# A change to a kernel

A Trainium2 kernel in raw Bass. Each change is traced through the code before it is run; then its result is given, and at the end why.

## The inputs

From the reference program:

~~~python
kernel_name = 'mk_early_fusion_d1_tok_img2048_r4_1f2298'
~~~

The reference program's inputs, by name, type and shape:

~~~text
x: float32 [8, 256, 64, 2]
txt: float32 [8, 128, 512]
L0_tok_log_dt: float32 [256]
L0_tok_log_w_real: float32 [256, 64]
L0_tok_w_imag: float32 [256, 64]
L0_attn_W_to_kv: float32 [128, 512]
L0_attn_W_compress: float32 [64, 128]
L0_attn_ln_gamma: float32 [64]
L0_attn_ln_beta: float32 [64]
L0_attn_W_q_comp: float32 [64, 64]
L0_attn_W_kv_comp: float32 [128, 64]
L0_attn_W_comp2lat: float32 [128, 64]
L0_attn_W_out_res: float32 [512, 128]
L0_attn_b_out_res: float32 [512]
L0_ffn_gate_weight: float32 [8, 512]
L0_ffn_gate_w: float32 [8, 352, 512]
L0_ffn_up_w: float32 [8, 352, 512]
L0_ffn_down_w: float32 [8, 512, 352]
L0_ffn_sh_gate_w: float32 [704, 512]
L0_ffn_sh_up_w: float32 [704, 512]
L0_ffn_sh_down_w: float32 [512, 704]
~~~

## The kernel

This version passes the check below. Parts that the changes do not touch are left out, as marked.

~~~python
from contextlib import ExitStack
import concourse.bass as bass
import numpy as np
from concourse import mybir
F32 = mybir.dt.float32
I32 = mybir.dt.int32
U32 = mybir.dt.uint32
F16 = mybir.dt.float16
BF16 = mybir.dt.bfloat16
ALU = mybir.AluOpType
ACT = mybir.ActivationFunctionType
AX = mybir.AxisListType
P = 128
B, H, N, D = 8, 256, 64, 512
TXT = 128
S = H + TXT
# ... lines 17 to 19 left out
DC = 64
E, EG = 8, 4
F = 352
KC = D // P
FCH = [0, P, F - P]
BLK = 2 * KC * F + len(FCH) * D
# ... lines 26 to 28 left out
HALF = N
PW, AW = 64, 8
HC = 32
NCHUNK = H // HC
# ... lines 33 to 37 left out
WORK = 8784
# ... lines 39 to 46 left out
MCH = 11
GCH, UCH = 6, 5
# ... lines 49 to 52 left out
for b in range(1, B):
    UNITS[SH_UNITS * b - 3:SH_UNITS * b + 1] = [(b, 0)] + [(b - 1, u) for u in range(MCH, SH_UNITS)]
# ... lines 55 to 60 left out
class Steps:
    def __init__(self, sem, names, looped=False):
        self.sem, self.names, self.looped, self.done = sem, list(names), looped, 0
        assert len(set(self.names)) == len(self.names)
    def at(self, name, i=0):
        n = self.names.index(name) + 1
        if not self.looped:
            return n
        return (i + 1) * len(self.names) + n
# ... lines 70 to 73 left out
    def now(self, name):
        assert self.names[self.done % len(self.names)] == name, (name, self.names[self.done % len(self.names)])
        self.done += 1
        return self.sem
def columns(items):
    cols, at = {}, 0
    for name, width in items:
# ... lines 81 to 84 left out
ROPE, NROPE = columns([("cos", S), ("sin", S), ("mask", P)])
# ... lines 86 to 101 left out
def fill(cols, n, values):
    t = np.zeros((P, n), np.float32)
    for name, value in values.items():
# ... lines 105 to 110 left out
def rope_table():
    dim = np.arange(0, DC, 2, dtype=np.float32) / np.float32(DC)
    inv = np.float32(1.0) / np.power(np.float32(10000.0), dim, dtype=np.float32)
# ... lines 114 to 116 left out
    table = fill(ROPE, NROPE, {"cos": np.concatenate([cos] * 4), "sin": np.concatenate([-sin, sin, -sin, sin])})
    halves = np.concatenate([np.where(np.arange(P)[None, :] > p, NEG, 0.0), np.eye(P)], axis=1).astype(np.float32)
    at = ROPE["mask"][0]
    table[:, at:at + P] = np.ascontiguousarray((halves.view(np.uint32) >> 16).astype(np.uint16)).view(np.float32)
    return table
# ... lines 122 to 133 left out
def build(nc, a):
    with ExitStack() as ctx:
        def sb(name, shape, dt=F32):
            return ctx.enter_context(nc.sbuf_tensor(name, shape, dt))
        def sem(name):
            return ctx.enter_context(nc.semaphore(name))
        def steps(name, names, looped=False):
            return Steps(sem(name), names, looped)
        big = sb("big", [P, NB * BLK])
        work = sb("work", [P, WORK])
# ... lines 144 to 146 left out
        PS = ctx.enter_context(nc.psum_tensor("PS", [P, 8, 512], F32))
        def cut(tile, at, *dims):
            n = int(np.prod(dims))
            v = tile[:, at:at + n]
            if len(dims) == 1:
                return v
            names = "abcd"[:len(dims)]
            return v.rearrange(f"p ({' '.join(names)}) -> p {' '.join(names)}", **dict(zip(names, dims)))
# ... lines 155 to 161 left out
        htok = cut(big, HT0, NT, D)
        Q = H * AW
        Y = cut(big, 0, B * AW, P)
        G3 = 3 * Q
        COS, U, V = cut(big, 4 * Q, G3), cut(big, 7 * Q, Q), cut(big, 8 * Q, Q)
        R2 = 9 * Q + NPAR + NROPE
        SIN = cut(big, R2, G3)
        ZR, WR, B1 = (COS[:, k * Q:(k + 1) * Q] for k in range(3))
        ZI, WI_, B2 = (SIN[:, k * Q:(k + 1) * Q] for k in range(3))
        P2, G1, G2 = ([cut(big, R2 + (3 + 2 * k + u) * Q, Q) for u in range(2)] for k in range(3))
        TURN, KT = cut(big, R2 + 3 * Q, G3), cut(big, R2 + 6 * Q, G3)
        MAG_B, CR, CI = cut(big, 0, Q), cut(big, 3 * Q, Q), cut(big, R2 + 9 * Q, Q)
        MAG_ZW = PS.rearrange("p b x -> p (b x)")[:, 0:2 * H * (AW - 1)].rearrange("p (h a) -> p h a", a=AW - 1)
        WARM = 7
        assert 2 * H * (AW - 1) <= WARM * 512
        assert R2 + 10 * Q <= NB * BLK
# ... lines 178 to 183 stand in the diff
        PAR0 = 9 * Q
        par, rope = cut(big, PAR0, NPAR), cut(big, PAR0 + NPAR, NROPE)
        WB = cut(big, NB * BLK - AW * DC, AW, DC)
        TXT_T0 = cut(big, XT1_AT, AW, P)
        assert XT1_AT + AW * P <= NB * BLK - AW * DC and HT0 + 22 * D >= R2 + 9 * Q
# ... lines 189 to 199 left out
        set_v = steps("set_v", [
            "xk", "xk2", "xf", "xf2", "xbits", "xnum", "xden", "xrec", "xe", "x", "rho", "rho8", "rho64", "s", "k", "k2", "s1", "s2", "s3", "r", "r2"]
            + [f"{x}{k}" for k in "zw" for x in ("n", "m", "f")]
            + ["a2", "b2", "m2", "im2", "den", "rden", "em", "sh2", "emsh", "t2", "er", "t3", "ei", "p1", "p2", "p3", "Dr", "p4", "p5", "p6", "Di",
               "al0", "al1", "be0", "be1"]
            + [f"{x}{g}" for g in GROUPS for x in ("kt",)]
            + ["A1", "A2", "B1", "U", "B2", "V"] + [f"{x}{g}" for g in range(2) for x in ("sin", "cos")])
        set_a = steps("set_a", ["ew", "xt", "th", "mag_zw", "mag_b", "sh", "ch"] + [f"t{g}" for g in GROUPS]
                      + [f"{x}{g}" for g in GROUPS for x in ("sin", "abs", "cos")])
        FIRSTS = ("cos_zw", "sin_zw", "b1_re", "b1_im", "b2_re", "b2_im")
        set_g = steps("set_g", [f"first_{x}" for x in FIRSTS] + ["wsum", "cos2", "sin2"])
# ... lines 211 to 223 stand in the diff
        tr_v = steps("tr_v", [f"bank{k}" for k in range(0, 2 * B, 2)])
        tr_a = steps("tr_a", [f"bank{k}" for k in range(1, 2 * B, 2)])
        XK, XF, XTH, XBITS = (cut(work, k * H, H) for k in (4, 6, 8, 9))
        BASE, RHOB = cut(work, 12 * H, 3 * H), cut(work, 16 * H, 3 * H)
        DT, EW, WI, S_, KS, TH, SH, CH, RZ, RW, RHO, R, X1, X2 = (
            SA[0], SA[1], SA[2], SA[3], SA[4], SA[5], SA[6], SA[7], BASE[:, 0:H], BASE[:, H:2 * H], RHOB[:, 2 * H:3 * H], BASE[:, 2 * H:3 * H], SA[8], SA[9])
        X3, X4, X5 = SA[10], SA[11], SA[15]
        AL, BE = SH, CH
        assert 19 * H <= 16 * H + 2 * Q
        def tok_sync(sp):
            sp.dma_start(cut(work, 0, 2 * H), a["dt_w"]).then_inc(s_dt, 16)
# ... lines 235 to 242 left out
            sp.wait_ge(set_v.sem, set_v.at("V"))
            sp.dma_start(htok[:, 22:24, :], a["txt"][:, 0:2, :]).then_inc(s_txt[0], 16)
            sp.dma_start(TXT_T0.rearrange("p a t -> p (a t)"), a["txt_T"][:, 0:AW * P]).then_inc(s_txt_T[0], 16)
            sp.wait_ge(tok_p.sem, tok_p.at(f"mm{NCHUNK - 1}b"))
            sp.dma_start(TXT_T1[:, 0].rearrange("p a t -> p (a t)"), a["txt_T"][:, AW * P:2 * AW * P]).then_inc(s_txt_T[1], 16)
            sp.dma_start(htok[:, 6:12:3, :], a["txt"][:, 2:4, :]).then_inc(s_txt[1], 16)
            sp.wait_ge(cm_p.sem, cm_p.at("c0"))
            sp.dma_start(TXT_T1[:, 1:3].rearrange("p k a t -> p (k a t)"), a["txt_T"][:, 2 * AW * P:]).then_inc(s_txt_T[2], 16)
            sp.dma_start(htok[:, 12:22:3, :], a["txt"][:, 4:8, :]).then_inc(s_txt[2], 16)
        def by_8(x):
            return x.rearrange("p (h a) -> p h a", a=AW)
        def powers(x):
            return by_8(x)[:, :, 1:AW]
        def group(x, g):
            return x[:, g * Q:(g + 1) * Q]
        def firsts_done(eng):
            eng.wait_ge(set_g.sem, set_g.at(f"first_{FIRSTS[-1]}"))
        def tok_scalar(act):
# ... lines 261 to 267 left out
            for j in range(1, AW):
                last = act.activation(MAG_ZW[:, :, j - 1], RHOB[:, 0:2 * H], ACT.Exp, scale=float(j))
            last.then_inc(set_a.now("mag_zw"), 1)
            for j in range(1, AW):
# ... lines 272 to 278 left out
            for g in GROUPS:
                for j in range(1, AW):
# ... lines 281 to 283 left out
                    else:
                        last = act.activation(out.bitcast(I32), (RZ, RW)[g], ACT.Copy, scale=float(j) * TURN_STEPS)
# ... lines 286 to 295 left out
            act.wait_ge(set_g.sem, set_g.at("wsum"))
            for x, part, mean in (("kv", pc("to_kv"), ec("centre_kv")), ("c", pc("compress_T"), ec("centre_c"))):
                act.activation(part, part, ACT.Copy, accum_out=mean).then_inc(wb_a.now(x + "_sum"), 1)
                act.wait_ge(wb_a.sem, wb_a.at(x + "_sum"))
                act.activation(mean, mean, ACT.Copy, scale=-1.0 / (D if x == "kv" else DC)).then_inc(wb_a.now(x + "_mean"), 1)
                act.wait_ge(wb_a.sem, wb_a.at(x + "_mean"))
# ... lines 302 to 313 stand in the diff
            tables(0)
            tables(1)
            load_norm(act, 0)
            load_norm(act, 1)
            for n in CHUNKS:
                if n + 2 < NCHUNK:
                    tables(n + 2)
                for x in range(2):
                    act.wait_ge(tok_p.sem, tok_p.at(f"mm{n}{'ab'[x]}"))
# ... lines 323 to 330 stand in the diff
                if n == NCHUNK - 2:
                    split(act, 0)
                    split(act, 1)
        def load_norm(act, q):
            if q >= 2:
                act.wait_ge(nm_square, q - 1)
            act.dma_start(stage_of(q % 2), a["shared"][:, q * SP_COLS:(q + 1) * SP_COLS]).then_inc(nm_load[q % 2], 16)
        def square_norm(act, q):
            act.wait_ge(nm_load[q % 2], 16 * (q // 2 + 1))
            act.activation(stage_of(q % 2), stage_of(q % 2), ACT.Square, accum_out=NORM[:, q:q + 1]).then_inc(nm_square, 1)
            if q + 2 < MCH:
                load_norm(act, q + 2)
# ... lines 343 to 347 left out
            return PS[:, 4 + k % 4, :].rearrange("p (a t b) -> p t a b", a=4, t=2)
        def hc(x):
            return x.rearrange("p (h c) -> p h c", c=B)
        def grid(x):
            return x.rearrange("p (h c a) -> p h c a", c=8, a=8)
        def slow(x, n, h0, h1):
# ... lines 354 to 359 stand in the diff
            for name, out, value in zip(FIRSTS, (cos_zw, sin_zw, b1[0:HALF], b1[HALF:P], b2[0:HALF], b2[HALF:P]),
                                        (1.0, 0.0, 1.0, 0.0, 0.0, 1.0)):
                pool.memset(out, value).then_inc(set_g.now(f"first_{name}"), 1)
                pool.wait_ge(set_g.sem, set_g.at(f"first_{name}"))
            pool.wait_ge(s_par, 16)
            pool.wait_ge(set_v.sem, set_v.at("m2"))
            pool.tensor_tensor(pc("out_res_T"), pc("to_kv"), pc("out_res_T"), ALU.add).then_inc(set_g.now("wsum"), 1)
            pool.wait_ge(set_v.sem, set_v.at("V"))
            pool.wait_ge(set_a.sem, set_a.at("cos2"))
            pool.tensor_tensor(powers(B1), powers(B1), powers(MAG_B), ALU.mult).then_inc(set_g.now("cos2"), 1)
# ... lines 370 to 383 stand in the diff
            v = nc.vector
            def own():
                dve.wait_ge(set_v.sem, set_v.last())
            act_done = lambda name: dve.wait_ge(set_a.sem, set_a.at(name))
            dve.wait_ge(s_dt, 16)
# ... lines 389 to 410 left out
            v.tensor_scalar(RHOB[:, H:2 * H], RHO, 8.0, None, ALU.mult).then_inc(set_v.now("rho8"), 1)
            v.tensor_scalar(RHOB[:, 0:H], RHO, 64.0, None, ALU.mult).then_inc(set_v.now("rho64"), 1)
# ... lines 413 to 418 left out
            for n, c in enumerate((C1, C2, C3)):
# ... lines 420 to 457 left out
            v.tensor_tensor(X1, X3, WI, ALU.mult).then_inc(set_v.now("p1"), 1)
            v.tensor_tensor(X5, X2, EW, ALU.mult).then_inc(set_v.now("p2"), 1)
# ... lines 460 to 483 left out
            over = lambda x: x.unsqueeze(2).broadcast_to([P, H, B])
            v.tensor_tensor(hc(U), hc(CR), over(AL), ALU.mult).then_inc(set_v.now("A1"), 1)
            v.tensor_tensor(hc(V), hc(CR), over(BE), ALU.mult).then_inc(set_v.now("A2"), 1)
            own()
            v.tensor_tensor(hc(CR), hc(CI), over(BE), ALU.mult).then_inc(set_v.now("B1"), 1)
            own()
            v.tensor_tensor(U, U, CR, ALU.add).then_inc(set_v.now("U"), 1)
            v.tensor_tensor(hc(CI), hc(CI), over(AL), ALU.mult).then_inc(set_v.now("B2"), 1)
            own()
            v.tensor_tensor(V, V, CI, ALU.subtract).then_inc(set_v.now("V"), 1)
            act_done("mag_zw")
            for g in range(2):
                sin, cos, mag = powers(group(SIN, g)), powers(group(COS, g)), MAG_ZW[:, g * H:(g + 1) * H, :]
                act_done(f"cos{g}")
                v.tensor_tensor(sin, sin, mag, ALU.mult).then_inc(set_v.now(f"sin{g}"), 1)
# ... lines 499 to 519 stand in the diff
                for half in range(2):
                    mm = pe.matmul(PS[HALF * half:HALF * (half + 1), 7, part * DC:(part + 1) * DC],
                                   pc("to_kv")[:, part * DC:(part + 1) * DC], pc("compress_T"), start=True, stop=True)
            mm.then_inc(wb_p.now("wb"), 1)
            pe.wait_ge(s_late, 16)
            pe.wait_ge(wb_a.sem, wb_a.at("wb"))
            pe.wait_ge(set_v.sem, set_v.at("cos1"))
            keep_warm(pe, 9)
            for n in CHUNKS:
                u = n % 2
# ... lines 530 to 549 stand in the diff
            if k >= 4:
                t = tr_v if k % 2 == 0 else tr_a
                pe.wait_ge(t.sem, t.at(f"bank{k - 4}"))
            for x in range(4):
                mm = pe.transpose(PS[:, 4 + k % 4, x * P:(x + 1) * P], Y[:, 4 * k + x, :], ident)
            mm.then_inc(tr_p.now(f"bank{k}"), 1)
# ... lines 556 to 560 left out
        def alloc(*dims, dt=F32):
            at = area[0]
            area[0] += int(np.prod(dims))
            assert area[0] <= PAR0 or at >= R2 and area[0] <= HT0
            return cut(big, at, *dims)
        CH_T, QR = alloc(S), alloc(S)
        area[0] = R2
        CN = alloc(PAIRS, 3, 2 * DC)
        KROT, TQ, TK, VS, OT = alloc(S), alloc(S), alloc(S), alloc(3, P), alloc(S)
        CSQ = alloc(2 * 6, DC)
        WO = alloc(D)
        PR = [alloc(6 * P) for _ in range(2)]
# ... lines 573 to 575 left out
        RX = [cut(big, k * D, D) for k in range(3)]
        XS = [cut(big, (3 + k) * D, D).bitcast(F16) for k in range(3)]
# ... lines 578 to 581 left out
        def small(*dims):
            at = st_at[0]
            st_at[0] += int(np.prod(dims))
            return cut(work, at, *dims)
        ST, MV, RS, VT, CVAR, CRS = small(NT, 6), small(NT, 2), small(NT), small(NT), small(NT), small(NT)
        NMAX, NMS, SUM, RSUM = small(2, 3), small(2, 3), small(2, 3), small(2, 3)
        NORM, NB_MAX, KSC, OSC = small(MCH), small(6), small(1), small(1)
# ... lines 589 to 612 left out
        AC = [small(F).bitcast(F16) for _ in range(2)]
# ... lines 614 to 617 left out
        assert st_at[0] <= WORK
        EXPC = cut(work, sc_at, SLOT_TILES, E)
        X = [cut(big, HT0 + slot_of(0, 2) * D + u * D, D) for u in range(4)]
        XT = [XT[0], cut(work, x_at, D), cut(big, XT1_AT + 2 * D, D), XT[1]]
        assert HT0 + slot_of(0, 2) * D + 2 * D == XT1_AT
# ... lines 623 to 625 left out
        XT_SH = [x_turned(work, ro_at), x_turned(big, XT1_AT)]
        look_at = R2 + D + -(R2 + D) % 8
        XT_LOOK = [x_turned(big, look_at + u * 3 * D) for u in range(2)]
        assert (SHARED_BLOCK + 3) * BLK <= look_at and look_at + 6 * D <= (SHARED_BLOCK + 4) * BLK
        A_HIGH, A_LOW = (cut(work, ro_at + 3 * D + k * GCH * S // 2, GCH * S // 2).bitcast(F16).rearrange("p (m x) -> p m x", m=GCH) for k in range(2))
        SG_SH = [cut(work, ro_at + 3 * D + GCH * S, S), cut(work, x_at + PIECE, S)]
        assert ro_at + 3 * D + GCH * S + S <= st_at[0] and PIECE + S <= 2 * D
        TXT_T1 = cut(work, ro_at, 3, AW, P)
        STAGE = [STAGE0, cut(work, x_at, PIECE)]
        STAGE_SHARED = STAGE + [cut(work, ro_at + 3 * AW * P + k * PIECE, PIECE) for k in range(2)]
        STAGE_LATE = STAGE + [cut(big, BLK - (2 - k) * PIECE, PIECE) for k in range(2)] + [cut(work, ro_at + k * PIECE, PIECE) for k in range(2)]
        STAGE_LATE.append(cut(big, HT0 + slot_of(0, 2) * D, PIECE))
        assert 3 * AW * P + 2 * PIECE <= 3 * D + GCH * S + S and 6 * D + 2 * PIECE <= BLK and PIECES == 8 and 2 * PIECE <= 3 * D
# ... lines 639 to 648 left out
        cm_p = steps("cm_p", ["c0", "c1", "wo", "c2", "c3"])
        cm_a = steps("cm_a", ["cn0", "cn1", "wo", "cn2", "cn3"])
        SPREAD = ["d", "d2", "ve", "vo", "eps"]
        LN_PAIRS = ((0, 1), (1, 2), (2, PAIRS))
        ln_v = steps("ln_v", [x for g, (p0, p1) in enumerate(LN_PAIRS) for x in (
            [f"st{p}_{w}" for p in range(p0, p1) for w in W6] + [f"{x}_{g}" for x in SPREAD + ["sq", "cv"]]
            + [f"vc{p}" for p in range(p0, p1)] + [f"chn_{g}"])])
        ln_g = steps("ln_g", ["crs_0"] + [f"hb0_{w}" for w in W6] + ["crs_1"] + [f"hb1_{w}" for w in W6] + ["crs_2"]
                     + [f"hb{p}_{w}" for p in range(2, PAIRS) for w in W6])
        at_p = steps("at_p", [f"{x}{i}" for i in range(PAIRS) for x in (
            ["ct", "q", "qr", "k", "v", "kr", "sc0_", "sc1_", "pt0_", "pt1_", "ptb", "O0_", "O1_"] + [f"out{w}_" for w in OUT_ORDER])])
        at_a = steps("at_a", [f"{x}{i}" for i in range(PAIRS) for x in (
            ["chT", "vs"] + [f"exp{bt}{t}_" for bt in range(2) for t in (1, 2, 0)] + ["pt0_", "pt1_", "oT"])])
        at_v = steps("at_v", [f"{x}{i}" for i in range(PAIRS) for x in (
            ["q1", "q2", "q", "k1", "k2", "k", "mx01_", "mx02_", "mx00_", "nms0_", "mx11_", "mx12_", "mx10_", "nms1_", "rsum", "ptb"])])
        oa_v = steps("oa_v", [f"h{w}_{i}" for i in range(PAIRS) for w in OUT_ORDER])
        os_v = steps("os_v", [f"st{w}_{i}" for i in range(PAIRS) for w in W6])
# ... lines 666 to 673 left out
        C_BANK = (0, 4, 4, 6)
        def compress(pe, p):
            pe.wait_ge(s_txt_T[min(p, 2)], 16)
            for j in range(3):
                for part in range(AW):
                    for half in range(2):
# ... lines 680 to 684 left out
                        mm = pe.matmul(PS[:, C_BANK[p] + half, j * DC:(j + 1) * DC], x, WB[rows, part, :], start=(part == 0), stop=(part == AW - 1))
            mm.then_inc(cm_p.now(f"c{p}"), 1)
        def turn_tensor_prologue(pe):
            pe.wait_ge(wb_a.sem, wb_a.at("wb"))
# ... lines 689 to 700 left out
        def copy_turned(act, k):
            act.wait_ge(tr_p.sem, tr_p.at(f"bank{k}"))
            act.activation(tr_out(k), tr_in(k), ACT.Copy).then_inc(tr_a.now(f"bank{k}"), 1)
# ... lines 704 to 738 left out
        def squares(dve, g, p0, p1):
            v, at = nc.vector, slice(p0 * 6, p1 * 6)
            cn, sq = cn_groups(p0, p1), CSQ[:, 0:6 * (p1 - p0), :]
            dve.wait_ge(cm_a.sem, cm_a.at(f"cn{p1 - 1}"))
# ... lines 743 to 750 left out
        def scale_c(dve, g, p0, p1):
            at = slice(p0 * 6, p1 * 6)
            dve.wait_ge(ln_g.sem, ln_g.at(f"crs_{g}"))
            cn = cn_groups(p0, p1)
            nc.vector.tensor_tensor(cn, cn, CRS[:, at].unsqueeze(2).broadcast_to([P, (p1 - p0) * 6, DC]), ALU.mult).then_inc(
# ... lines 756 to 768 left out
        def c_scale(pool, g, p0, p1):
            at = slice(p0 * 6, p1 * 6)
            pool.wait_ge(ln_v.sem, ln_v.at(f"vc{p1 - 1}"))
# ... lines 772 to 776 left out
        def gpsimd_prologue(pool):
# ... lines 778 to 782 left out
            pool.tensor_tensor(gate_T[:], gate_T[:], lc("w_scale").broadcast_to([P, KC * E]), ALU.mult).then_inc(s_gate16, 1)
# ... lines 784 to 802 left out
        for n in range(43, B * SH_UNITS):
            u = UNITS[n][1]
            if n < 86:
                count_here = 0 if u in UP_UNITS else 2 if u >= MCH else 1
# ... lines 807 to 809 left out
            else:
                count_here = 2 if n in (97, 98) else int(n < 97 or u in (2, 4, 5, 7, 9, MCH))
                LATE_COUNT[n] = min(count_here, len(LATE_PIECES) - PIECES - sum(LATE_COUNT))
        assert sum(LATE_COUNT) == len(LATE_PIECES) - PIECES
# ... lines 814 to 826 left out
        def piece_out(q, part):
            if q < SHARED_PIECES:
                at = 2 * SHARED0 + (part * SHARED_PIECES + q) * SP_COLS
                return WEIGHTS16[:, at:at + SP_COLS]
            block, k = piece_of(q)
            at = (2 * block + part) * BLK + k * PIECE
            return WEIGHTS16[:, at:at + PIECE]
        def place(q):
            if q < SHARED_PIECES:
                return q % 4 if q < MCH else q % 2
# ... lines 837 to 853 left out
        def load_piece(eng, q):
            if q < 2:
                eng.wait_ge(nm_square, MCH - q)
# ... lines 857 to 861 left out
            if q == 2:
                eng.wait_ge(tok_p.sem, tok_p.at(f"mm{NCHUNK - 1}b"))
            if PLACES[q] in (4, 5):
                eng.wait_ge(ff_p, after(6, MCH - 1))
            if PLACES[q] == 6:
                for b in range(2):
                    eng.wait_ge(s_out[b], 3 * 16)
            eng.dma_start(stage(q), piece_in(q)).then_inc(s_stage[PLACES[q]], 16)
# ... lines 870 to 876 stand in the diff
                act.wait_ge(ln_g.sem, ln_g.at(f"hb{PAIRS - 1}_5"))
            if q == FIRST_OF[6]:
                for b in range(2):
                    act.wait_ge(s_out[b], 3 * 16)
            if q == FIRST_OF[5]:
# ... lines 882 to 889 left out
                for b in range(4, 6):
                    act.wait_ge(s_out[b], 3 * 16)
            if q >= SHARED_PIECES and piece_of(q) == (8, 3):
                act.wait_ge(s_out[6], 3 * 16)
            act.activation(piece_out(q, 0), stage(q), ACT.Copy, scale=W_SCALE).then_inc(sp_high, 1)
# ... lines 895 to 901 stand in the diff
            pe.wait_ge(wb_a.sem, wb_a.at("wb"))
            pe.matmul(PS[:, 7, 0:MCH], lc("ones"), NORM, start=True, stop=True).then_inc(nb_p, 1)
        def bound(dve):
            v = nc.vector
            def own():
# ... lines 907 to 911 left out
            up = PS[:, 7, 1:MCH]
# ... lines 913 to 925 left out
        def moments(dve, i, h):
            v = nc.vector
            t0 = i * 6 + 3 * "ab".index(h)
            at = slice(t0, t0 + 3)
# ... lines 930 to 935 left out
        def deviation(pool, i, h):
            t0 = i * 6 + 3 * "ab".index(h)
            pool.wait_ge(xm_v.sem, xm_v.at(f"m_eps{i}{h}"))
            pool.tensor_tensor(RS[:, t0:t0 + 3], RS[:, t0:t0 + 3], lc("minus_half")[:, 0:3], ALU.pow).then_inc(xm_g.now(f"rs{i}{h}"), 1)
        def norm_row(dve, t):
            i, w = t // 6, t % 6
            dve.wait_ge(xm_g.sem, xm_g.at(f"rs{i}{'ab'[w // 3]}"))
# ... lines 943 to 946 left out
        def row_high(act, t):
# ... lines 948 to 950 left out
            act.activation(XS[t % 3][:, 0:D], RX[t % 3], ACT.Copy).then_inc(lg_high, 1)
# ... lines 952 to 962 left out
        def bank_free(pe, n):
# ... lines 964 to 971 left out
            if u >= MCH:
                pe.wait_ge(ff_add, b * 3 + u - MCH + 1)
# ... lines 974 to 977 left out
        def logits(pe, k, x):
            if k:
                pe.wait_ge(lg_read, k)
            for t in range(3):
                for c in range(KC):
                    g_high, g_low = (GATE16[:, (part * KC + c) * E:(part * KC + c + 1) * E] for part in range(2))
                    mm = passes(pe, PS[:, 7, t * E:(t + 1) * E], x[:, t, c, :], x[:, t, KC + c, :], g_high, g_low, c == 0, c == KC - 1)
            mm.then_inc(lg_logit, 1)
        def ffn_tensor(pe, n0, n1):
            for n in range(n0, n1):
# ... lines 988 to 990 left out
                if b == 0 and u < MCH:
# ... lines 992 to 994 left out
                if u < MCH:
                    for c in range(KC):
                        at = 2 * SHARED0 + (u * KC + c) * P
                        high, low = (WEIGHTS16[:, at + part * NSH * BLK:at + part * NSH * BLK + P] for part in range(2))
                        mm = passes(pe, PS[:, bank, 0:S].rearrange("p (t x) -> p t x", t=3), high, low,
                                    XT_SH[b % 2][:, :, c, :], XT_SH[b % 2][:, :, KC + c, :], c == 0, c == KC - 1)
                else:
                    t = u - MCH
                    for m in range(GCH):
                        if (b, t) == (0, 0):
                            low_done(pe, MCH + m)
# ... lines 1006 to 1008 left out
                        at = 2 * SHARED0 + MCH * SP_COLS + m * D
                        d_high, d_low = (WEIGHTS16[:, at + part * NSH * BLK:at + part * NSH * BLK + D] for part in range(2))
# ... lines 1011 to 1013 left out
                        else:
                            mm = passes(pe, PS[:, bank, :], a_high, a_low, d_high, d_low, m == 0, m == GCH - 1)
                mm.then_inc(ff_p, 1)
        def rows_of(m):
            return slice(P // 2, P) if m == HALF_M else slice(0, P)
        def ffn_scalar(act, n0, n1):
            for n in range(n0, n1):
# ... lines 1021 to 1033 left out
                if u in UP_UNITS:
# ... lines 1035 to 1039 left out
                    act.activation(A_HIGH[rows_of(m), m, :], SG_SH[g % 2][rows_of(m), :], ACT.Copy).then_inc(ff_hi, 1)
# ... lines 1041 to 1078 left out
        def q_tensor(pe, i):
# ... lines 1080 to 1082 left out
            for blk in range(3):
                mm = pe.transpose(PS[:, 3, blk * P:(blk + 1) * P], CN[:, i, blk, :], ident)
            mm.then_inc(at_p.now(f"ct{i}"), 1)
        def qkv_tensor(pe, i):
# ... lines 1087 to 1093 left out
            for blk in range(3):
                mm = pe.matmul(PS[:, 3, blk * P:(blk + 1) * P], CH_T[:, blk * P:(blk + 1) * P], pc("v"), start=True, stop=True)
            mm.then_inc(at_p.now(f"v{i}"), 1)
            pe.wait_ge(at_v.sem, at_v.at(f"q1{i}"))
            pe.matmul(PS[:, 0, 0:S], pc("k_rot"), CH_T, start=True, stop=True).then_inc(at_p.now(f"kr{i}"), 1)
        def scores_tensor(pe, i):
# ... lines 1100 to 1102 left out
            for tb in (2, 0, 1):
                for bt in range(2):
                    half = slice(DC * bt, DC * (bt + 1))
                    pe.matmul(score(bt, tb), QR[half, tb * P:(tb + 1) * P], KROT[half, 0:(tb + 1) * P], start=(tb > 0), stop=False)
            for bt in range(2):
                for tb in (2, 0, 1):
                    mm = pe.matmul(score(bt, tb)[:, tb * P:(tb + 1) * P], one, mask, start=False, stop=(tb < 2))
                mm.then_inc(at_p.now(f"sc{bt}_{i}"), 1)
        PAIR_BLOCKS = [(sb, tb) for sb in range(3) for tb in range(sb, 3)]
        def turn_probs(pe, i, bt):
            pe.wait_ge(at_a.sem, at_a.at(f"exp{bt}0_{i}"))
            for n in range(4):
                sb, tb = PAIR_BLOCKS[n]
                at = P_AT[tb] + sb * P
                mm = pe.transpose(PS[:, bt, n * P:(n + 1) * P], PR[bt][:, at:at + P], ident)
            mm.then_inc(at_p.now(f"pt{bt}_{i}"), 1)
            if bt == 1:
                for other in range(2):
                    for n in range(4, 6):
                        sb, tb = PAIR_BLOCKS[n]
                        at = P_AT[tb] + sb * P
                        mm = pe.transpose(PS[:, 2, (2 * other + n - 4) * P:(2 * other + n - 3) * P], PR[other][:, at:at + P], ident)
                mm.then_inc(at_p.now(f"ptb{i}"), 1)
        def values_tensor(pe, i):
            pe.wait_ge(at_a.sem, at_a.at(f"pt1_{i}"))
            pe.wait_ge(at_v.sem, at_v.at(f"ptb{i}"))
            for sb in range(3):
                for bt in range(2):
                    mm = pe.matmul(PS[DC * bt:DC * (bt + 1), 3, sb * P:S], VS[:, sb, DC * bt:DC * (bt + 1)],
                                   PT[bt][:, T_AT[sb]:T_AT[sb] + (3 - sb) * P], start=(sb == 0), stop=(sb == 2))
                    if sb == 2:
                        mm.then_inc(at_p.now(f"O{bt}_{i}"), 1)
        def out_tensor(pe, i, tbs=range(3)):
# ... lines 1136 to 1139 left out
            for tb in tbs:
# ... lines 1141 to 1143 left out
                for bt in range(2):
                    half, w = slice(DC * bt, DC * (bt + 1)), 3 * bt + tb
                    pe.matmul(PS[:, OUT_BANK[w], :], OT[half, tb * P:(tb + 1) * P], WO[half, :], start=True, stop=True).then_inc(
# ... lines 1147 to 1519 left out
        def v_scalar(act, i):
            act.wait_ge(at_p.sem, at_p.at(f"v{i}"))
            act.activation(VS, PS[:, 3, 0:S].rearrange("p (a b) -> p a b", a=3), ACT.Copy).then_inc(at_a.now(f"vs{i}"), 1)
# ... lines 1523 to 1529 left out
        def probs_scalar(act, i, bt):
            act.wait_ge(at_p.sem, at_p.at(f"pt{bt}_{i}"))
            act.activation(PT[bt][:, 0:4 * P], PS[:, bt, :], ACT.Copy).then_inc(at_a.now(f"pt{bt}_{i}"), 1)
        def out_scalar(act, i):
            act.wait_ge(at_p.sem, at_p.at(f"O1_{i}"))
            act.activation(OT, PS[:, 3, 0:S], ACT.Copy).then_inc(at_a.now(f"oT{i}"), 1)
# ... lines 1536 to 1549 left out
        def attn_scalar(act):
# ... lines 1551 to 1570 left out
            act.activation(WO, PS[:, 7, :], ACT.Copy).then_inc(cm_a.now("wo"), 1)
# ... lines 1572 to 1655 left out
        def attn_sync(sp):
# ... lines 1657 to 1669 left out
            def load_turned(b):
                if b >= 2:
                    sp.wait_ge(ff_p, after(b - 2, MCH - 1))
# ... lines 1673 to 1705 left out
        def turn_rows(sp, t):
# ... lines 1707 to 1710 left out
            if t == 2:
                sp.wait_ge(ff_p, after(B - 1, MCH - 1))
# ... lines 1713 to 1737 left out
        def pick(key, values, n, rank, best, sel, tmp):
# ... lines 1739 to 1743 left out
            nc.vector.tensor_tensor(tmp, tmp, lc(rank).unsqueeze(1).broadcast_to([P, NT, n]), ALU.mult).then_inc(did("rk_" + key), 1)
# ... lines 1745 to 1780 left out
            nc.vector.tensor_copy(MS.rearrange("p t e -> p (t e)"), PS[:, 7, 0:NT * E]).then_inc(did("before"), 1)
# ... lines 1782 to 1796 left out
        def route_slots():
# ... lines 1798 to 1800 left out
            nc.vector.tensor_tensor(INCL, INCL, BASE.unsqueeze(2).broadcast_to([P, E, NT]), ALU.add).then_inc(did("exclb"), 1)
# ... lines 1802 to 1825 left out
        def route_offsets():
            own()
            nc.vector.tensor_tensor(EXPC[0:1], lc("slot_tile")[0:1].unsqueeze(2).broadcast_to([1, SLOT_TILES, E]),
                            TINCL[0:1].unsqueeze(1).broadcast_to([1, SLOT_TILES, E]), ALU.is_ge).then_inc(did("cmp"), 1)
# ... lines 1830 to 1882 left out
        GB, UB, TBK, OB = (1, 2), (3, 4), 5, (6, 7)
        big16 = big[:].bitcast(F16)
        def moe_tensor(pe, m, offset, x_sem, between=None):
# ... lines 1886 to 1890 left out
            def product(i, c, k, wo):
                bank, done = ((GB[c % 2], m.gate), (UB[c % 2], m.up))[k]
                x = XT16[c % 4]
                for ch in range(KC):
                    at = (k * KC + ch) * F
                    mm = passes(PS[:, bank, 0:F], x[:, ch * P:(ch + 1) * P], x[:, (KC + ch) * P:(KC + ch + 1) * P],
                                wo(at, F, P), wo(BLK + at, F, P), ch == 0, ch == KC - 1)
                mm.then_inc(done, 1)
            def turn_a(i, c):
# ... lines 1900 to 1903 left out
                for part in range(2):
                    for j, at in enumerate(FCH):
                        to = (part * len(FCH) + j) * P
                        mm = pe.transpose(PS[:, TBK, :].bitcast(F16)[:, to:to + P], AC[u][:, part * F + at:part * F + at + P], ident16)
                mm.then_inc(m.aturn, 1)
            def down(i, c):
# ... lines 1910 to 1914 left out
                for j in range(len(FCH)):
                    at = 2 * KC * F + j * D
                    high, low = (AT[u][:, (part * len(FCH) + j) * P:(part * len(FCH) + j + 1) * P] for part in range(2))
                    mm = passes(PS[:, OB[u], :], high, low, wo(at, D, P), wo(BLK + at, D, P), j == 0, j == len(FCH) - 1)
                mm.then_inc(m.down, 1)
# ... lines 1920 to 1935 left out
        def moe_scalar(act, m, split=None):
            nb = m.nb
            def copy_a(i, c):
# ... lines 1939 to 1941 left out
                act.activation(AT[c % 2], PS[:, TBK, :].bitcast(F16)[:, 0:2 * len(FCH) * P], ACT.Copy).then_inc(m.acopy, 1)
            def high(i, c):
# ... lines 1944 to 1947 left out
                act.activation(AC[u][:, 0:F], SG[u], ACT.Copy, scale=ARC[:, u:u + 1]).then_inc(m.high, 1)
# ... lines 1949 to 2004 left out
        def routed_gpsimd(pool):
# ... lines 2006 to 2041 left out
            pool.wait_ge(ff_p, after(B - 1, MCH - 1))
# ... lines 2043 to 2062 left out
        def nine_scalar(act, i, c):
# ... lines 2064 to 2067 left out
            if 0 <= k < PIECES:
                act.wait_ge(s_nine[k % 4], 16 * (k // 4 + 1))
                at = 2 * LAST_BLOCK * BLK + k * PIECE
                act.activation(big16[:, at:at + PIECE], big[:, SHARED0 + k * PIECE:SHARED0 + (k + 1) * PIECE], ACT.Copy, scale=W_SCALE).then_inc(nine_high, 1)
# ... lines 2072 to 2116 left out
def layouts(x):
# ... lines 2118 to 2131 left out
    def shared_block():
        gate, up, down = (x[f"L0_ffn_sh_{k}_w"] for k in ("gate", "up", "down"))
        half = np.concatenate([gate[UCH * P:], up[UCH * P:]], 0)
# ... lines 2135 to 2176 left out
~~~

## The check

Each version is built for the chip and then run in the instruction-level simulator with its race detector on. The run must end, and the outputs must be finite and agree with the reference within bounds. A version can fail by a data race, a semaphore race, a deadlock, NaN or inf, wrong values, a read of memory that it has not written, or a refusal by the build. The simulator fills memory that was never written with NaN and refuses most reads of bytes that still belong to an earlier tile.

## Change 1, to the kernel above

~~~diff
--- before.py
+++ after.py
@@ -178,6 +178,8 @@
         SA = [cut(work, k * H, H) for k in range(16)]
         P1 = [cut(work, 16 * H + u * Q, Q) for u in range(2)]
         assert Q == HC * PW
+        HQ, PB_AT = Q // 2, 528
+        PB1, PB2 = ([x[u][:, HQ:Q] for u in range(2)] + [cut(work, PB_AT + k * HQ, HQ)] for k, x in enumerate((P1, P2)))
         s_early, s_dt, s_w, s_c, s_late, s_par, s_rope, s_gate = (
             sem(n) for n in ("s_early", "s_dt", "s_w", "s_c", "s_late", "s_par", "s_rope", "s_gate"))
         s_txt, s_txt_T = [sem(f"s_txt{k}") for k in range(3)], [sem(f"s_txt_T{k}") for k in range(3)]
@@ -211,13 +213,14 @@
         wb_a = steps("wb_a", ["kv_sum", "kv_mean", "kv", "c_sum", "c_mean", "c", "wb"])
         wb_p = steps("wb_p", ["wb"])
         CHUNKS = range(NCHUNK)
-        def pieces(n):
-            return (("a", 0, HC // 2), ("b", HC // 2, HC)) if n == 0 else (("", 0, HC),)
-        def end_of(n):
-            return f"{n}{pieces(n)[-1][0]}"
-        tok_v = steps("tok_v", [f"{x}_{n}{k}" for n in CHUNKS for k, _, _ in pieces(n) for x in (("P1", "P2", "G1") if n % 2 == 0 else ("P1", "G1"))])
-        tok_g = steps("tok_g", [f"{x}_{n}{k}" for n in CHUNKS for k, _, _ in pieces(n) for x in (("G2",) if n % 2 == 0 else ("P2", "G2"))])
-        tok_t = steps("tok_t", [f"{x}_{n}" for n in CHUNKS for x in (("zw", "wi") if n % 2 == 0 else ("zw",))])
+        s_sum = [sem(f"s_sum{r}") for r in range(3)]
+        def summed(n):
+            return 16 * (n // 3 + (n % 3 > 0))
+        ahead_b = lambda n: [f"{x}_{n + 1}b" for x in ("P1", "P2")] if n + 1 < NCHUNK else []
+        tok_v = steps("tok_v", [f"{x}_0{k}" for k in "ab" for x in ("P1", "P2", "G1")] + ahead_b(0) + [
+            name for n in CHUNKS[1:] for name in [f"P1_{n}a", f"G1_{n}a"] + ahead_b(n) + [f"G1_{n}b"]])
+        tok_g = steps("tok_g", ["G2_0a", "G2_0b"] + [f"{x}_{n}{k}" for n in CHUNKS[1:] for x, k in (("P2", "a"), ("G2", "a"), ("G2", "b"))])
+        tok_t = steps("tok_t", [f"{x}_{n}" for n in CHUNKS for x in ("zw", "wi")])
         tok_e = steps("tok_e", [f"ev{n}{x}" for n in CHUNKS for x in "ab"])
         tok_p = steps("tok_p", [f"mm{n}{x}" for n in CHUNKS for x in "ab"])
         tr_p = steps("tr_p", [f"bank{k}" for k in range(2 * B)])
@@ -302,12 +305,12 @@
                 act.activation(part, part, ACT.Identity, bias=mean).then_inc(wb_a.now(x), 1)
             def tables(n):
                 if n >= 2:
-                    act.wait_ge(tok_v.sem, tok_v.at(f"G1_{end_of(n - 2)}"))
+                    act.wait_ge(tok_v.sem, tok_v.at(f"G1_{n - 2}b"))
                 act.activation(PS[:, 4 + n % 2, :].rearrange("p (g x) -> p g x", g=2),
                                COS.rearrange("p (g x) -> p g x", g=3)[:, 0:2, n * HC * 8:(n + 1) * HC * 8], ACT.Copy).then_inc(
                     tok_t.now(f"zw_{n}"), 1)
-                if n % 2 == 0:
-                    act.activation(PS[:, 6, 0:HC * 8], WI_[:, n * HC * 8:(n + 1) * HC * 8], ACT.Copy).then_inc(tok_t.now(f"wi_{n}"), 1)
+                at = n % 2 * HC * 8
+                act.activation(PS[:, 6, at:at + HC * 8], WI_[:, n * HC * 8:(n + 1) * HC * 8], ACT.Copy).then_inc(tok_t.now(f"wi_{n}"), 1)
             act.wait_ge(wb_p.sem, wb_p.at("wb"))
             act.activation(WB, PS[:, 7, :].rearrange("p (a d) -> p a d", a=AW), ACT.Copy).then_inc(wb_a.now("wb"), 1)
             act.wait_ge(set_v.sem, set_v.at("cos1"))
@@ -323,8 +326,9 @@
                     act.activation(Y[:, :, n * 16 + x * 8:n * 16 + x * 8 + 8],
                                    PS[:, 2 * (n % 2) + x, :].rearrange("p (h c) -> p c h", h=8), ACT.Copy).then_inc(
                         tok_e.now(f"ev{n}{'ab'[x]}"), 1)
-                for q in range(2 * n, min(2 * n + 2, MCH)):
-                    square_norm(act, q)
+                    if x == 0:
+                        for q in range(2 * n, min(2 * n + 2, MCH)):
+                            square_norm(act, q)
                 if n == NCHUNK - 3:
                     load_piece(act, 0)
                     load_piece(act, 1)
@@ -354,6 +358,8 @@
             return by_8(x)[:, n * HC + h0:n * HC + h1, :].unsqueeze(3).broadcast_to([P, h1 - h0, 8, 8])
         def fast(x, n, h0, h1):
             return by_8(x)[:, n * HC + h0:n * HC + h1, :].unsqueeze(2).broadcast_to([P, h1 - h0, 8, 8])
+        RANGE = {"a": (0, HC // 2), "b": (HC // 2, HC)}
+        HALVES = {k: slice(*r) for k, r in RANGE.items()}
         def tok_gpsimd(pool):
             cos_zw, sin_zw = (by_8(x[:, 0:2 * Q])[:, :, 0] for x in (COS, SIN))
             b1, b2 = (by_8(x)[:, :, 0] for x in (B1, B2))
@@ -370,14 +376,27 @@
             pool.tensor_tensor(powers(B2), powers(B2), powers(MAG_B), ALU.mult).then_inc(set_g.now("sin2"), 1)
             pool.wait_ge(set_v.sem, set_v.at("cos1"))
             pool.wait_ge(set_g.sem, set_g.at("sin2"))
-            for n in CHUNKS:
-                u = n % 2
+            def part(x, n, k):
+                return grid(x[n % 2])[:, HALVES[k]]
+            def g2(n, k):
                 if n >= 2:
-                    pool.wait_ge(tok_p.sem, tok_p.at(f"mm{n - 2}b"))
-                for k, h0, h1 in pieces(n):
-                    if u == 1:
-                        pool.tensor_tensor(grid(P2[u])[:, h0:h1], slow(WI_, n, h0, h1), fast(B2, n, h0, h1), ALU.mult).then_inc(tok_g.now(f"P2_{n}{k}"), 1)
-                    pool.tensor_tensor(grid(G2[u])[:, h0:h1], slow(V, n, h0, h1), fast(ZI, n, h0, h1), ALU.mult).then_inc(tok_g.now(f"G2_{n}{k}"), 1)
+                    pool.wait_ge(tok_p.sem, tok_p.at(f"mm{n - 2}{k}"))
+                pool.tensor_tensor(part(G2, n, k), slow(V, n, *RANGE[k]), fast(ZI, n, *RANGE[k]), ALU.mult).then_inc(tok_g.now(f"G2_{n}{k}"), 1)
+            def sum_b(n):
+                pool.wait_ge(tok_v.sem, tok_v.at(f"P2_{n}b"))
+                pool.dma_start(PB1[n % 3], PB2[n % 3], accum_op=ALU.add).then_inc(s_sum[n % 3], 16)
+            g2(0, "a")
+            g2(0, "b")
+            for n in CHUNKS[1:]:
+                if n >= 2:
+                    pool.wait_ge(tok_p.sem, tok_p.at(f"mm{n - 2}a"))
+                pool.tensor_tensor(part(P2, n, "a"), slow(WI_, n, *RANGE["a"]), fast(B2, n, *RANGE["a"]), ALU.mult).then_inc(tok_g.now(f"P2_{n}a"), 1)
+                g2(n, "a")
+                if n == 1:
+                    sum_b(1)
+                g2(n, "b")
+                if n + 1 < NCHUNK:
+                    sum_b(n + 1)
         def table(bank, at, h0, h1):
             return PS[:, bank, at:at + HC * 8].rearrange("p (h a) -> p h a", a=8)[:, h0:h1]
         def tok_vector(dve):
@@ -499,21 +518,39 @@
                 v.tensor_tensor(cos, cos, mag, ALU.mult).then_inc(set_v.now(f"cos{g}"), 1)
             own()
             dve.wait_ge(set_g.sem, set_g.at("sin2"))
-            for n in CHUNKS:
-                u = n % 2
+            to = [P, HC // 2, 8, 8]
+            def p1(n, k, out):
+                v.tensor_tensor(out, table(4 + n % 2, HC * 8, *RANGE[k]).unsqueeze(3).broadcast_to(to), fast(B1, n, *RANGE[k]), ALU.mult).then_inc(
+                    tok_v.now(f"P1_{n}{k}"), 1)
+            def p2(n, k, out):
+                dve.wait_ge(tok_t.sem, tok_t.at(f"wi_{n}"))
+                v.tensor_tensor(out, table(6, n % 2 * HC * 8, *RANGE[k]).unsqueeze(3).broadcast_to(to), fast(B2, n, *RANGE[k]), ALU.mult).then_inc(
+                    tok_v.now(f"P2_{n}{k}"), 1)
+            def g1(n, k):
                 if n >= 2:
-                    dve.wait_ge(tok_p.sem, tok_p.at(f"mm{n - 2}b"))
+                    dve.wait_ge(tok_p.sem, tok_p.at(f"mm{n - 2}{k}"))
+                v.tensor_tensor(grid(G1[n % 2])[:, HALVES[k]], slow(U, n, *RANGE[k]), table(4 + n % 2, 0, *RANGE[k]).unsqueeze(2).broadcast_to(to),
+                                ALU.mult).then_inc(tok_v.now(f"G1_{n}{k}"), 1)
+            def powers_b(n):
+                if n >= 3:
+                    dve.wait_ge(tok_p.sem, tok_p.at(f"mm{n - 3}b"))
                 dve.wait_ge(tok_t.sem, tok_t.at(f"zw_{n}"))
-                for k, h0, h1 in pieces(n):
-                    to = [P, h1 - h0, 8, 8]
-                    v.tensor_tensor(grid(P1[u])[:, h0:h1], table(4 + u, HC * 8, h0, h1).unsqueeze(3).broadcast_to(to), fast(B1, n, h0, h1), ALU.mult).then_inc(
-                        tok_v.now(f"P1_{n}{k}"), 1)
-                    if u == 0:
-                        dve.wait_ge(tok_t.sem, tok_t.at(f"wi_{n}"))
-                        v.tensor_tensor(grid(P2[u])[:, h0:h1], table(6, 0, h0, h1).unsqueeze(3).broadcast_to(to), fast(B2, n, h0, h1), ALU.mult).then_inc(
-                            tok_v.now(f"P2_{n}{k}"), 1)
-                    v.tensor_tensor(grid(G1[u])[:, h0:h1], slow(U, n, h0, h1), table(4 + u, 0, h0, h1).unsqueeze(2).broadcast_to(to), ALU.mult).then_inc(
-                        tok_v.now(f"G1_{n}{k}"), 1)
+                p1(n, "b", grid(PB1[n % 3]))
+                p2(n, "b", grid(PB2[n % 3]))
+            dve.wait_ge(tok_t.sem, tok_t.at("zw_0"))
+            for k in "ab":
+                p1(0, k, grid(P1[0])[:, HALVES[k]])
+                p2(0, k, grid(P2[0])[:, HALVES[k]])
+                g1(0, k)
+            powers_b(1)
+            for n in CHUNKS[1:]:
+                if n >= 2:
+                    dve.wait_ge(tok_p.sem, tok_p.at(f"mm{n - 2}a"))
+                p1(n, "a", grid(P1[n % 2])[:, HALVES["a"]])
+                g1(n, "a")
+                if n + 1 < NCHUNK:
+                    powers_b(n + 1)
+                g1(n, "b")
         def tok_tensor(pe):
             pe.wait_ge(wb_a.sem, wb_a.at("c"))
             for part in range(AW):
@@ -530,20 +567,22 @@
                 if n == NCHUNK - 1:
                     norms(pe)
                 for x in range(2):
-                    if x < len(pieces(n)):
-                        k = pieces(n)[x][0]
-                        pe.wait_ge(tok_v.sem, tok_v.at(f"G1_{n}{k}"))
-                        pe.wait_ge(tok_g.sem, tok_g.at(f"G2_{n}{k}"))
+                    k = "ab"[x]
+                    pe.wait_ge(tok_v.sem, tok_v.at(f"G1_{n}{k}"))
+                    pe.wait_ge(tok_g.sem, tok_g.at(f"G2_{n}{k}"))
+                    if n and x:
+                        pe.wait_ge(s_sum[n % 3], summed(n))
                     if n >= 2:
-                        pe.wait_ge(tok_e.sem, tok_e.at(f"ev{n - 2}{'ab'[x]}"))
+                        pe.wait_ge(tok_e.sem, tok_e.at(f"ev{n - 2}{k}"))
+                    powers_of = [PB1[n % 3], PB2[n % 3]] if x else [P1[u][:, 0:HQ], P2[u][:, 0:HQ]]
+                    products = [(power, coeff[u][:, x * HQ:(x + 1) * HQ]) for power in (powers_of[:1] if n and x else powers_of) for coeff in (G1, G2)]
                     for hr in range(8):
-                        for k in range(4):
+                        for m, (power, coeff) in enumerate(products):
                             for half in range(2):
-                                h = x * 16 + half * 8 + hr
+                                h = half * 8 + hr
                                 out = PS[HALF * half:HALF * (half + 1), 2 * u + x, hr * 64:(hr + 1) * 64]
-                                power, coeff = (P1, P2)[k // 2][u], (G1, G2)[k % 2][u]
                                 mm = pe.matmul(out, power[:, h * PW:(h + 1) * PW], coeff[:, h * 64:(h + 1) * 64],
-                                               start=(k == 0), stop=(k == 3))
+                                               start=(m == 0), stop=(m == len(products) - 1))
                     mm.then_inc(tok_p.now(f"mm{n}{'ab'[x]}"), 1)
             pe.wait_ge(tok_e.sem, tok_e.at(f"ev{NCHUNK - 1}b"))
         def turn_y(pe, k):
@@ -870,7 +909,7 @@
         def split(act, q):
             act.wait_ge(s_stage[PLACES[q]], 16 * PLACES[:q + 1].count(PLACES[q]))
             if q == 0:
-                act.wait_ge(tok_v.sem, tok_v.at("P1_2"))
+                act.wait_ge(tok_v.sem, tok_v.at("P1_2a"))
             if q == FIRST_OF[4]:
                 act.wait_ge(at_p.sem, at_p.at(f"out5_{PAIRS - 1}"))
                 act.wait_ge(os_v.sem, os_v.at(f"st5_{PAIRS - 1}"))
@@ -895,7 +934,7 @@
         def split_low(dve, q):
             dve.wait_ge(sp_high, q + 1)
             if q == 0:
-                dve.wait_ge(tok_g.sem, tok_g.at("G2_4"))
+                dve.wait_ge(tok_g.sem, tok_g.at("G2_4b"))
             nc.vector.scalar_tensor_tensor(piece_out(q, 1), stage(q), W_SCALE, piece_out(q, 0), ALU.mult, ALU.subtract).then_inc(sp_low, 1)
         def norms(pe):
             pe.wait_ge(nm_square, MCH)
~~~

### Trace

1. Hunks in order.
- 178: `HQ` = 1024. `PB1`, `PB2` have three slots: the upper halves of `P1[u]`, `P2[u]`, and a third cut from `work` at 528 and 1552.
- 211: new step lists, `s_sum[0..2]`, `summed`.
- 302: `tables` waits on `G1_{n-2}b` and writes `wi` every chunk into bank 6 at column `n%2*256`.
- 323: `square_norm` moves behind `ev{n}a`.
- 354: `RANGE`, `HALVES`.
- 370: the Pool loop goes by halves and adds an accumulating DMA `PB1 += PB2`.
- 499: the DVE loop goes by halves; `powers_b` runs one chunk ahead and reads bank 6.
- 530: PE waits on `s_sum` and uses two products for b halves.
- 870, 895: renamed waits.

2. Step names. DVE issues P1, P2, G1 for 0a and 0b, then `P1_1b`, `P2_1b`, then per chunk `P1_na`, `G1_na`, the ahead pair, `G1_nb`. This equals `tok_v`; at n=7 `ahead_b` is empty and so is the call. Pool issues `G2_0a`, `G2_0b`, then P2a, G2a, G2b, as `tok_g` lists. `P1_2a` and `G2_4b` both exist.

3. `summed(n)`. `s_sum[1]` counts n=1,4,7: 16, 32, 48; the formula gives 16·(0+1), 16·(1+1), 16·(2+1). `s_sum[2]` counts n=2,5: 16, 32, matching. `s_sum[0]` counts n=3,6: 16·1, 16·2, matching. Is the next increment ordered after the earlier wait? `sum_b(4)` waits on `P2_4b`, which follows `dve.wait_ge(... mm1b)`, and `mm1b` follows PE's wait for 16. One DMA is in flight per semaphore.

4. Slot rotation. The b halves use slot n%3: chunk 0 slot 0, chunk 1 slot 1, chunk 2 slot 2, chunk 3 slot 0. `powers_b(3)` waits on `mm0b`, the last reader of slot 0; `powers_b(7)` waits on `mm4b` for slot 1. `mm{n-3}b` follows that slot's DMA through `s_sum`. The a halves stay in `P1[u][:, 0:HQ]` and `P2[u][:, 0:HQ]`, guarded by `mm{n-2}a` on DVE and on Pool. The DMA reads `PB1` and `PB2` after `P2_{n}b`; the counter value covers the earlier `P1_{n}b`. Accumulation is issued from GpSimd, which the Trainium skill page "DMA: Bandwidth & Descriptors" requires, and both operands are in SBUF.

5. Values. The sum P1·G1 + P1·G2 + P2·G1 + P2·G2 equals (P1+P2)·G1 + (P1+P2)·G2. With `power` and `coeff` cut to a half, `h = half*8 + hr` runs 0 to 15, and 16·64 = 1024 = `HQ`. For n=0, x=1, four products read `PB1[0]`, `PB2[0]`, which are the halves DVE wrote through `HALVES["b"]`. The arithmetic is preserved.

6. Third slot in `work`. It covers 528 to 2575, under `P1` at 4096. The setup arrays there (`SA`, `AL`, `BE`, `XK`) are last read by DVE at `B2`, before `own()`. ACT's setup reads precede `cos1` and `cos2`, which DVE observes directly or through `sin2` on Pool. Later users: `load_piece` q=0,1 is issued at n=5, while slot 2 is live until `mm5b`. `STAGE0`, `stage_of` and the start of `st_at` are in lines left out, so an overlap cannot be decided.

7. Banks 4 and 5. `tables(n)` writes bank 4+n%2 after `G1_{n-2}b`, the last DVE read of that bank for chunk n-2. After `G1_{n-2}b`, DVE reads bank 4+(n-1)%2 in `p1(n-1,"a")` and `g1(n-1,"a")`, then waits on `zw_n` before `p1(n,"b")`. These two banks never see both engines at once.

8. Bank 6, first trips. ACT runs `tables(0)` then `tables(1)` with no wait, since `n >= 2` is false: `zw_0` (1), `wi_0` (2, columns 0 to 255), `zw_1` (3), `wi_1` (4, columns 256 to 511). DVE runs `p2(0,"a")` after `dve.wait_ge(tok_t.sem, tok_t.at("wi_0"))`, value 2, and reads `table(6, 0, 0, 16)`, columns 0 to 127 of bank 6, on all 128 partitions. Is that read ordered against the write `wi_1`? DVE first waits for value 3 or 4 in `powers_b(1)`, after both `p2(0,k)`. ACT waits on no `tok_v` step before `wi_1`; its first such wait is `G1_0b` in `tables(2)`. So the ACT write of columns 256 to 511 and the DVE reads `P2_0a`, `P2_0b` of columns 0 to 255 have no order in either direction.

9. Does the column split make it safe? The Trainium skill page "PSUM — Partial Sum Buffer" states that two different engines on one bank and 32-partition quadrant collide even on disjoint columns, a ScalarE write against a VectorE read included, and that guarding must go by bank and quadrant, not by address. Both accesses span all four quadrants. In the earlier version `if n % 2 == 0` kept `tables(1)` out of bank 6, and `tables(2)` wrote it only after chunk 0's last `G1`. That guard is removed. In time, `wi_1` (256 columns) probably ends while DVE still runs the 1024-element `p1(0,"a")`, but no semaphore states that, so the pair is an unordered bank conflict on every schedule.

10. Bank 6, later trips. `wi_2` follows `G1_0b` (`tok_v` 6). DVE's next instructions are `P1_1b` (7) and `P2_1b` (8), the latter reading columns 384 to 511 of bank 6 after waiting only for `wi_1`. ACT's `wi_2` writes columns 0 to 255 of that bank, released at value 6, so it is unordered with `P2_1b` and close to it in time. From n=3 on, `G1_{n-2}b` comes after `P2_{n-1}b` in DVE's list (for example `P2_2b` precedes `G1_1b`), so `wi_3` to `wi_7` are ordered after the previous read, and `p2(n,"b")` waits on `wi_n`. The fault is confined to `wi_1` and `wi_2`.

11. Deadlock check. At trip n ACT needs `G1_nb` for `tables(n+2)`; DVE reaches it after `zw_{n+1}`, `wi_{n+1}` (issued at trip n-1) and `mm{n-2}b`, which needs `ev{n-4}b`, already issued. Pool's `sum_b(n+1)` needs `P2_{n+1}b`, which needs `mm{n-2}b`, independent of Pool's later work. `norms` at n=7 needs 11 squares, finished at n=5 (q=10), and `load_piece(0)` still comes after them. No cycle forms.

12. `G1`/`G2` reuse waits on `mm{n-2}{k}` per half, which matches the half each matmul group reads.

13. Weighing. Names, semaphore counts, slot reuse and arithmetic close. The `work` overlap of the third slot is undecided, and would be met around chunks 2 to 5. The conflict in bank 6 between `wi_1` and `P2_0a`/`P2_0b` is unordered on every schedule and arises in chunk 0, and the second, `wi_2` against `P2_1b`, follows at once and is likely to overlap in time as well. The forecast is a data race reported as a PSUM bank conflict on bank 6.

Verdict before the run: it fails with a data race (chance of passing: 17 in 100).

### Result

The version failed with a data race.

~~~text
PsumBankConflict: PSUM bank conflict (core 0): DVE READ(PS) and the earlier Activation WRITE(PS) both use PSUM bank 6, partitions 0-31, and nothing orders them: the earlier instruction is Activation instruction #60 and engine DVE is only synchronized with Activation instructions through #58.
Prior Instruction I-481 : ACT Activation out=[dt.float32@PS_set+3328:[[4096, 128], [1, 256]]] in=[dt.float32@big_set+24002:[[43520, 128], [1, 256]], 0, 1, 0] func=ActivationFunctionType.Copy  update:S[tok_t]++1
Current Instruction I-2540 : DVE TensorTensor wait:S[tok_t]>=2 out=[dt.float32@big_set+27842:[[43520, 128], [1, 1024]]] in=[dt.float32@PS_set+3072:[[4096, 128], [1, 128], [0, 8]], dt.float32@big_set+25794:[[43520, 128], [8, 16], [0, 8], [1, 8]]] op=AluOpType.mult  update:S[tok_v]++1
~~~

## Trying a fix

Steps 8 to 10 found it. Activation #60 (I-481, `PS_set+3328`) is `wi_1`; I-2540 (`PS_set+3072`, wait `tok_t` >= 2) is `P2_0a`, synchronized through #58, `wi_0`. Each `wi_n` must follow `P2_{n-1}b`, which also covers step 10's `wi_2` against `P2_1b`.

~~~diff
--- before.py
+++ after.py
@@ -310,4 +310,6 @@
                                COS.rearrange("p (g x) -> p g x", g=3)[:, 0:2, n * HC * 8:(n + 1) * HC * 8], ACT.Copy).then_inc(
                     tok_t.now(f"zw_{n}"), 1)
+                if n:
+                    act.wait_ge(tok_v.sem, tok_v.at(f"P2_{n - 1}b"))
                 at = n % 2 * HC * 8
                 act.activation(PS[:, 6, at:at + HC * 8], WI_[:, n * HC * 8:(n + 1) * HC * 8], ACT.Copy).then_inc(tok_t.now(f"wi_{n}"), 1)
~~~

`wi_1` now waits for `tok_v` 5 and `wi_2` for 8; later chunks already met the order through `G1_{n-2}b`. DVE reaches `P2_0b` with `zw_0` and `wi_0`, and `P2_1b` with `zw_1` and `wi_1`, so no cycle forms and no count changes. The remaining risk is a hidden overlap of the third slot in `work`, 528 to 2575, with arrays in left-out lines. The regular order elsewhere makes passing likely. Chance of passing: 80 in 100.

The patched version passed the check.

The pass confirms that ordering `wi_n` behind `P2_{n-1}b` removes the conflict and leaves no deadlock; the patched version was not run on a chip. It is a cure: the new wait sits between writer and reader at n=1 and n=2, and adds no order from n=3 on. It gives up the overlap of `wi_1` with chunk 0's `P2` reads and of `wi_2` with `P2_1b`, and holds back ACT's following work, `load_norm` included.

## Why change 1 failed

The rule is the one of the Trainium skill page "PSUM — Partial Sum Buffer": two engines must be ordered per bank and quadrant, even on disjoint columns. In the kernel before the change `if n % 2 == 0` kept odd chunks out of bank 6.

On a chip, overlap in time would raise `PSUM_COLLISION`, and the colliding read would mostly return wrong data, by that page, which found that a write colliding only with a read landed intact; whether this pair overlaps on a chip was not measured.

The trace in hindsight. Step 8 decided it, and step 9 supplied the bank rule; both hold.

Step 10's second conflict, `wi_2` against `P2_1b`, stands by the code, though the failing run stopped before it; the patched version orders that pair too. Step 6 rested on left-out lines; the patched version leaves `PB_AT` unchanged and passes, which settles the `work` overlap for the simulator. The timing remarks in steps 9, 10 and 13 ("probably ends", "close to it in time", "likely to overlap") were guesses.

To carry over. When a change double-buffers a PSUM table by column offset inside one bank, check that each access by one engine is ordered through semaphores against every access by another engine to the same bank and 32-partition quadrant, above all in the first trips, where a wait such as `if n >= 2` is skipped.
